# A change to a kernel

A Trainium2 kernel in raw Bass. Each change is traced through the code before it is run; then its result is given, and at the end why.

## The inputs

The reference program's inputs, by name, type and shape:

~~~text
L0_attn_x: float32 [16, 256, 128]
L0_attn_W_qkv: float32 [384, 128]
L0_attn_W_out: float32 [128, 128]
L0_ffn_centroids: float32 [16, 128]
L0_ffn_expert_biases: float32 [16]
L0_ffn_Wr: float32 [16, 128, 128]
L0_ffn_br: float32 [16, 128]
L0_ffn_Ws: float32 [2, 128, 128]
L0_ffn_bs: float32 [2, 128]
L1_attn_ln_gamma: float32 [128]
L1_attn_ln_beta: float32 [128]
L1_attn_w_qkv: float32 [128, 3072]
L1_attn_w_out: float32 [1024, 128]
L1_ffn_w1_w: float32 [512, 128]
L1_ffn_w1_s: float32 [512]
L1_ffn_w2_w: float32 [512, 128]
L1_ffn_w2_s: float32 [512]
L1_ffn_h1_w: float32 [512, 512]
L1_ffn_h1_s: float32 [512]
L1_ffn_h2_w: float32 [512, 512]
L1_ffn_h2_s: float32 [512]
L1_ffn_w3_w: float32 [128, 512]
L1_ffn_w3_s: float32 [128]
~~~

## The kernel

This version passes the check below. Parts that the changes do not touch are left out, as marked.

~~~python
import concourse.bass as bass
from concourse import mybir
from contextlib import ExitStack
def block_kernel(nc, x, w, const, out):
    F32 = mybir.dt.float32
    U32 = mybir.dt.uint32
    ALU = mybir.AluOpType
    ACT = mybir.ActivationFunctionType
    AX = mybir.AxisListType
    P = 128
    SEQS, LEN, E = x.shape
    T = LEN // P
    EPS = 1e-5
    LA_GROUPS, LA_PER_GROUP, LA_D = 4, 4, 8
    LA_HEADS = LA_GROUPS * LA_PER_GROUP
    EXPERTS, PER_BANK = 16, 4
    UNITS_B = T * EXPERTS // PER_BANK
    HEADS, D = 16, 64
    PAIRS = HEADS // 2
    INNER = HEADS * D
    BLK = 512
# ... lines 22 to 27 stand in the diff
        def sb(name, shape, dt=F32):
            return ctx.enter_context(nc.sbuf_tensor(name, shape, dt))
        def sem(name):
            return ctx.enter_context(nc.semaphore(name))
        X = sb("X", [P, SEQS * T, E])
        XnT = sb("XnT", [P, SEQS * LEN])
        U = sb("U", [P, SEQS * T, E])
        xT = sb("xT", [P, 2, LEN])
        stat = sb("stat", [P, T, 6])
# ... lines 37 to 43 stand in the diff
        ident = sb("ident", [P, P])
        tri = sb("tri", [P, P])
        hm = sb("hm", [P, LA_PER_GROUP])
        gm = sb("gm", [P, LA_GROUPS])
        sm = sb("sm", [P, LA_HEADS, LA_D + 1])
        iota = sb("iota", [P, EXPERTS])
        half = sb("half", [2, P])
        rope = sb("rope", [P, T, 2, 2, D])
        la_qkv = sb("la_qkv", [P, 3 * E])
        la_out = sb("la_out", [P, E])
        centT = sb("centT", [P, EXPERTS])
        ebias = sb("ebias", [P, EXPERTS])
        WrT = sb("WrT", [P, EXPERTS * E])
        br = sb("br", [EXPERTS, E])
        WsT = sb("WsT", [P, 2, E])
        Wsh = sb("Wsh", [P, E])
        bs = sb("bs", [2, E])
        gb = sb("gb", [P, 2])
        w_qkv = sb("w_qkv", [P, 3 * INNER])
        w_out = sb("w_out", [P, PAIRS, E])
# ... lines 64 to 67 left out
        w3T = sb("w3T", [P, HID_T, E])
# ... lines 69 to 71 left out
        s3 = sb("s3", [P, E])
        WORK = 2 * (2 * PAIRS * LEN + T * INNER) + 3 * 2 * LEN * 2 + 2 * PAIRS * LEN + 6 * BLK + 8 * HEADS
        work = sb("work", [P, WORK])
        top = [0]
        def carve(*shape):
            n = 1
            for s in shape:
                n *= s
            a = work[:, top[0]:top[0] + n]
            top[0] += n
            assert top[0] <= WORK
            names = "abcde"[:len(shape)]
            if len(shape) > 1:
                a = a.rearrange(f"p ({' '.join(names)}) -> p {' '.join(names)}",
                                **{c: s for c, s in zip(names, shape)})
            return a
        bank = [ctx.enter_context(nc.psum_tensor(f"bank{b}", [P, BLK], F32)) for b in range(8)]
# ... lines 89 to 96 stand in the diff
        x_ready = [sem(f"x_ready{l}") for l in range(LAYERS)]
        a_qk, a_v = sem("a_qk"), sem("a_v")
        y_ready = [sem(f"y_ready{l}") for l in range(LAYERS)]
        n_stats = [sem(f"n_stats{r}") for r in range(5)]
        n_rstd = [sem(f"n_rstd{r}") for r in range(5)]
        n_yn = [sem(f"n_yn{r}") for r in range(5)]
        n_x = [sem(f"n_x{r}") for r in range(5)]
        n_xn = [sem(f"n_xn{r}") for r in range(5)]
        n_u = [sem(f"n_u{r}") for r in range(5)]
        n_tp = [sem(f"n_tp{r}") for r in range(5)]
        n_xnT = [sem(f"n_xnT{r}") for r in range(5)]
        v_chain = [sem(f"v_chain{r}") for r in range(5)]
        p_chain = [sem(f"p_chain{r}") for r in range(5)]
        def reached(count):
            return max(count, 0) if isinstance(count, int) else count
        def at_most_all(count):
            return min(count, SEQS) if isinstance(count, int) else count
        def wait_apart(eng, s, value, held, held_value):
            if not isinstance(value, int):
                eng.lower_val(value)
            eng.wait_ge(held, held_value)
            eng.wait_ge(s, value)
        def i_is(i, *ns):
            return isinstance(i, int) and i in ns
        class Chain:
            def __init__(self, eng, s, per_step):
                self.eng, self.s, self.n = eng, s, per_step
            def begin(self, i):
                self.i, self.k = i, 0
            def mark(self, ins):
                ins.then_inc(self.s, 1)
                self.k += 1
# ... lines 129 to 135 stand in the diff
            for i in range(peeled):
                step(i, i % 2)
            with eng.Fori(peeled // 2, SEQS // 2 - 1) as j:
                for p in range(2):
# ... lines 140 to 149 stand in the diff
            return (buf[:, bass.ds(i * T + t, 1), :] if not isinstance(i, int)
                    else buf[:, i * T + t:i * T + t + 1, :])
        def seq_cols(buf, i):
            return buf[:, bass.ds(i * LEN, LEN)] if not isinstance(i, int) else buf[:, i * LEN:(i + 1) * LEN]
        POST = [0, 1, 1, 1, 1]
        PRE = [1, 1, 2, 1, 0]
        ROUNDS = [a + b for a, b in zip(POST, PRE)]
        def norm_vector(dve, r, ch, y_of, y_count=1):
            def stats(i, k, src):
                for t in range(T):
                    ch.mark(nc.vector.bn_stats(stat[:, t, :], src(t)))
                ch.need_apart()
                for t in range(T):
                    ins = nc.vector.bn_aggr(mv[:, t, :], stat[:, t, :])
# ... lines 164 to 167 left out
            def post_apply(i, p):
                dve.wait_ge(n_rstd[r], i * ROUNDS[r] + 1)
                dve.wait_ge(n_x[r], reached(i))
                for t in range(T):
                    ins = nc.vector.tensor_scalar(yn[:, t, :], y_of(p)[:, t, :], mv[:, t, 0:1],
                                                  rstd[:, t:t + 1], ALU.subtract, ALU.mult)
                ins.then_inc(n_yn[r], 1)
            def pre_stats(k):
                def piece(i, p):
                    if k == 0:
                        if r:
                            dve.wait_ge(n_x[r], i + 1)
                        stats(i, k, lambda t: tile_of(X, i, t).rearrange("p a e -> p (a e)"))
# ... lines 181 to 184 left out
            def pre_apply(k):
                final = k == PRE[r] - 1
                def piece(i, p):
                    dve.wait_ge(n_rstd[r], i * ROUNDS[r] + POST[r] + k + 1)
# ... lines 189 to 192 left out
                    for t in range(T):
                        src = tile_of(X, i, t).rearrange("p a e -> p (a e)") if k == 0 else xa[:, t, :]
                        ins = nc.vector.tensor_scalar((xn if final else xa)[:, t, :], src, mv[:, t, 0:1],
                                                      rstd[:, t:t + 1], ALU.subtract, ALU.mult)
# ... lines 197 to 201 left out
            pieces = [post_stats, post_apply] if POST[r] else []
            for k in range(PRE[r]):
                pieces += [pre_stats(k), pre_apply(k)]
            return pieces
        def norm_marks(r):
            return T * ROUNDS[r] + (T if PRE[r] == 2 else 0)
        def norm_pool(pool, r, i, k):
# ... lines 209 to 215 stand in the diff
                nc.gpsimd.tensor_tensor(xs, xs, yn[:, :, :], ALU.add).then_inc(n_x[r], 1)
# ... lines 217 to 229 stand in the diff
            else:
                ins = nc.scalar.activation(seq_cols(XnT, i), NT, ACT.Copy)
            ins.then_inc(n_xnT[r], 1)
        def layer_begins(eng, l):
            eng.wait_ge(n_xnT[l], SEQS)
            if l == 1:
                eng.wait_ge(n_u[1], SEQS)
        def pool_xT(pool, l, i, p):
            last_use, per_seq = ((a_v, 1), (b_x, UNITS_B), (c_junit, JUNITS), (d_u, 2))[l]
            pool.wait_ge(last_use, reached(per_seq * (i - 1)))
            nc.gpsimd.tensor_copy(xT[:, p, :], seq_cols(XnT, i)).then_inc(x_ready[l], 1)
        top[0] = 0
        VA = LA_D + 1
        neg = carve(BLK)
        ex = carve(BLK)
        qk = carve(2, BLK)
        qblk = carve(2, LA_PER_GROUP, LEN)
        kblk = carve(2, LA_GROUPS, LEN)
# ... lines 248 to 254 left out
        o = carve(T, E)
        oT = carve(LEN)
        QKB, TB, NB = bank[1], bank[2], bank[3]
        KTB = TB[:, 256:256 + P]
        STB = TB[:, 256:256 + LA_HEADS * VA]
        SC = bank[4:8]
        N = NB[:, 0:T * LA_HEADS * VA]
        NH = N.rearrange("p (h c) -> p h c", c=VA)
        a_neg, a_exp, a_feat, a_qb, a_kb, a_va = (
            sem(n) for n in ("a_neg", "a_exp", "a_feat", "a_qb", "a_kb", "a_va"))
        a_s, a_m = sem("a_s"), sem("a_m")
        a_kt, a_ktok, a_sg, a_state = (sem(n) for n in ("a_kt", "a_ktok", "a_sg", "a_state"))
        a_nd, a_den, a_rden, a_o, a_ot, a_oT = (
            sem(n) for n in ("a_nd", "a_den", "a_rden", "a_o", "a_ot", "a_oT"))
        G4 = LA_GROUPS
        UNITS_A = 2 * LA_GROUPS
        def la_qk_tensor(pe, i, p):
            pe.wait_ge(x_ready[LA], i + 1)
            pe.wait_ge(a_feat, reached(i))
            nc.tensor.matmul(QKB[:, 0:LEN], la_qkv[:, 0:E], xT[:, p, :], start=True, stop=True)
            nc.tensor.matmul(QKB[:, LEN:2 * LEN], la_qkv[:, E:2 * E], xT[:, p, :], start=True, stop=True)\
                .then_inc(a_qk, 1)
        def la_v_tensor(pe, i, p):
            pe.wait_ge(x_ready[LA], i + 1)
            pe.wait_ge(a_state, reached(i))
            for t in range(T):
                ins = nc.tensor.matmul(TB[:, t * E:(t + 1) * E], xT[:, p, t * P:(t + 1) * P],
                                       la_qkv[:, 2 * E:3 * E], start=True, stop=True)
            ins.then_inc(a_v, 1)
        def la_feat_vector(dve, i, p, part):
            if part == 0:
# ... lines 286 to 288 left out
            else:
                dve.wait_ge(a_exp, i + 1)
                dve.wait_ge(a_nd, reached(G4 * (i - 1)))
                nc.vector.scalar_tensor_tensor(qk[:, p, :], QKB[:, :], 0.0, ex, ALU.max, ALU.add)\
# ... lines 293 to 303 left out
        def la_blocks_scalar(act, i, p):
# ... lines 305 to 309 left out
            for g in range(LA_GROUPS):
                nc.scalar.activation(kblk[:, p, g, :], qk[:, p, LEN:2 * LEN], ACT.Copy, scale=gm[:, g:g + 1])\
# ... lines 312 to 321 left out
        def la_mask_vector(dve, i, g, t):
            u = 2 * g + t
            tri4 = tri[:, :].rearrange("p (o l) -> p o l", o=1).to_broadcast([P, LA_PER_GROUP, P])
            dve.wait_ge(a_s, UNITS_A * i + u + 1)
            dve.wait_ge(a_nd, reached(G4 * i + g - 1))
            nc.vector.tensor_tensor(at[:, u % 4, :, :], SC[u % 4][:, :].rearrange("p (j l) -> p j l", j=LA_PER_GROUP),
                                    tri4, ALU.mult).then_inc(a_m, 1)
        def la_ktok_tensor(pe, i, p):
            pe.wait_ge(a_va, i + 1)
            pe.wait_ge(a_oT, reached(i - 1))
            pe.wait_ge(a_feat, i + 1)
            nc.tensor.transpose(KTB, qk[:, p, LEN:LEN + P], ident[:, :]).then_inc(a_kt, 1)
        def la_ktok_scalar(act, i):
            act.wait_ge(a_kt, i + 1)
            act.wait_ge(a_sg, reached(i))
            nc.scalar.activation(ktok, KTB, ACT.Copy).then_inc(a_ktok, 1)
# ... lines 338 to 340 left out
        def la_state_vector(dve, i):
            dve.wait_ge(a_sg, i + 1)
            dve.wait_ge(a_nd, reached(G4 * i))
            nc.vector.tensor_tensor(state, STB, sm[:, :, :].rearrange("p h c -> p (h c)"), ALU.mult)\
# ... lines 345 to 361 left out
        def la_divide_vector(dve, i):
# ... lines 363 to 368 left out
            nc.vector.tensor_tensor(
                o.rearrange("p t (h c) -> p (t h) c", c=LA_D), NH[:, :, 0:LA_D],
                rden.rearrange("p (h c) -> p h c", c=1).to_broadcast([P, T * LA_HEADS, LA_D]), ALU.mult)\
                .then_inc(a_o, 1)
        def la_turn_tensor(pe, i):
            pe.wait_ge(a_o, i + 1)
            pe.wait_ge(a_state, at_most_all(i + 2))
            pe.wait_ge(a_va, at_most_all(i + 3))
            for t in range(T):
                ins = nc.tensor.transpose(TB[:, t * P:(t + 1) * P], o[:, t, :], ident[:, :])
            ins.then_inc(a_ot, 1)
        def la_turn_scalar(act, i):
            act.wait_ge(a_ot, i + 1)
            act.wait_ge(y_ready[LA], reached(i))
# ... lines 383 to 392 stand in the diff
        t8 = carve(T, 8)
        ixf = carve(T, 2)
        nm = carve(T)
        ez = carve(T, EXPERTS)
        zs = carve(T)
        e2 = carve(T, 2)
        rz = carve(T)
        g2 = carve(T, 2)
        oh = carve(2, T, EXPERTS)
# ... lines 402 to 407 stand in the diff
        b_z, b_nm, b_e, b_g, b_gt, b_gs, b_sh, b_acc = (
# ... lines 409 to 414 stand in the diff
            for t in range(T):
                ins = nc.tensor.matmul(RB[:, t * EXPERTS:(t + 1) * EXPERTS], xT[:, p, t * P:(t + 1) * P],
                                       centT[:, :], start=True, stop=True)
            ins.then_inc(b_z, 1)
        def moe_gates_tensor(pe, i, p):
            pe.wait_ge(b_g, i + 1)
            for t in range(T):
                ins = nc.tensor.transpose(RB[0:EXPERTS, 256 + t * P:256 + (t + 1) * P], gates[:, p, t, :],
                                          ident[:, :])
            ins.then_inc(b_gt, 1)
        MOE_ROUTER_MARKS = 13
        def moe_router_vector(dve, ch, i, p, part):
            if part == 0:
                dve.wait_ge(b_z, i + 1)
                bias = ebias[:, :].rearrange("p (o e) -> p o e", o=1).to_broadcast([P, T, EXPERTS])
                dve.wait_ge(b_e, reached(i))
                ch.mark(nc.vector.tensor_tensor(zr, RB[:, 0:T * EXPERTS].rearrange("p (t e) -> p t e", t=T),
                                                bias, ALU.add))
                ch.need_apart()
                for t in range(T):
                    ch.mark(nc.vector.max(t8[:, t, :], zr[:, t, :]))
                ch.need_apart()
                nc.vector.tensor_scalar(nm, t8[:, :, 0], -1.0, None, ALU.mult).then_inc(b_nm, 1)
                for t in range(T):
                    ch.mark(nc.vector.max_index(ix8[:, t, :], t8[:, t, :], zr[:, t, :]))
                ch.need()
                ch.mark(nc.vector.tensor_copy(ixf, ix8[:, :, 0:2]))
                return
            dve.wait_ge(b_e, i + 1)
            ch.mark(nc.vector.reciprocal(rz, zs))
            ch.need()
            for t in range(T):
                ch.mark(nc.vector.tensor_scalar(g2[:, t, :], e2[:, t, :], rz[:, t:t + 1], None, ALU.mult))
            ch.need()
            for t in range(T):
                for k in range(2):
                    ch.mark(nc.vector.tensor_scalar(oh[:, k, t, :], iota[:, :], ixf[:, t, k:k + 1],
                                                    g2[:, t, k:k + 1], ALU.is_equal, ALU.mult))
            ch.need()
            dve.wait_ge(b_gt, reached(i - 1))
            nc.vector.tensor_tensor(gates[:, p, :, :], oh[:, 0, :, :], oh[:, 1, :, :], ALU.add).then_inc(b_g, 1)
# ... lines 456 to 464 left out
        def moe_gates_scalar(act, i, p):
            act.wait_ge(b_gt, i + 1)
            act.wait_ge(b_sh, reached(i - 1))
# ... lines 468 to 474 stand in the diff
                nc.tensor.matmul(o, gT[:, p, t * P:(t + 1) * P], br[:, :], start=False, stop=False)
                ins = nc.tensor.matmul(o, half[:, :], bs[:, :], start=False, stop=True)
# ... lines 477 to 484 stand in the diff
        def moe_start_vector(dve, i, p):
            dve.wait_ge(b_sh, i + 1)
            for t in range(T):
                nc.vector.tensor_tensor(acc[:, p, t, :], SHB[:, t * E:(t + 1) * E],
                                        tile_of(U, i, t).rearrange("p a e -> p (a e)"), ALU.add)\
                    .then_inc(b_acc, 1)
        def moe_units_vector(dve, i, p, b, half_):
            if half_ == 0:
                for t in range(T):
                    dve.wait_ge(b_x, i * UNITS_B + b * T + t + 1)
            for k in range(half_ * PER_BANK // 2, (half_ + 1) * PER_BANK // 2):
# ... lines 496 to 508 stand in the diff
        V = carve(2, T, INNER)
        pr = carve(2, T, LEN)
        pn = carve(2, T, LEN)
        pT = carve(2, T, LEN)
        oTs = carve(2, PAIRS, LEN)
        rc = carve(2, BLK)
        rs_ = carve(2, BLK)
        rq = carve(2, BLK)
# ... lines 517 to 519 left out
        SB_, PB, OB, JB = bank[1:3], bank[3:5], bank[5], bank[6:8]
        c_s, c_max, c_exp, c_rec, c_pn, c_t, c_pte, c_v, c_oe = (
            sem(n) for n in ("c_s", "c_max", "c_exp", "c_rec", "c_pn", "c_t", "c_pte", "c_v", "c_oe"))
        c_junit = sem("c_junit")
        c_jv = sem("c_jv")
        c_js = sem("c_js")
        c_mul = sem("c_mul")
        c_rope = sem("c_rope")
# ... lines 528 to 535 left out
        place = {u: k for k, u in enumerate(order)}
# ... lines 537 to 540 left out
        def sa_unit_tensor(pe, i, p, unit):
# ... lines 542 to 548 left out
            if kind == "turn":
                pe.wait_ge(c_rope, i * ROPES + 4 * t + b + 1)
                for q in range(4):
                    ins = nc.tensor.transpose(bank_[:, q * P:(q + 1) * P], rq[:, b % 2, q * P:(q + 1) * P],
                                              ident[:, :])
            else:
                if k == 0:
                    pe.wait_ge(x_ready[SA], i + 1)
                ins = nc.tensor.matmul(bank_[:, :], xT[:, p, t * P:(t + 1) * P], w_qkv[:, b * BLK:(b + 1) * BLK],
                                       start=True, stop=True)
            ins.then_inc(c_junit, 1)
        def sa_unit_vector(dve, i, p, unit):
# ... lines 561 to 571 left out
            dst = [a[:, b % 2, :].rearrange("p (h s d) -> p h s d", s=2, d=D // 2) for a in (rc, rs_)]
            nc.vector.tensor_tensor(dst[0], src, table(0), ALU.mult)
            nc.vector.tensor_tensor(dst[1], src[:, :, ::-1, :], table(1), ALU.mult).then_inc(c_jv, 1)
        def sa_unit_pool(pool, i, p, unit):
# ... lines 576 to 581 left out
            back = 0 if b >= 2 or t > 0 else 1
            pool.wait_ge(c_junit, reached((i - back) * JUNITS + place[before] + 1))
            nc.gpsimd.tensor_tensor(rq[:, b % 2, :], rc[:, b % 2, :], rs_[:, b % 2, :], ALU.add)\
                .then_inc(c_rope, 1)
        def sa_unit_scalar(act, i, p, unit):
# ... lines 587 to 592 left out
            if kind == "v":
                dst = V[:, p, t, (b - 4) * BLK:(b - 3) * BLK]
                src = bank_[:, :]
            else:
                dst = (QT if b < 2 else KT)[:, p, 4 * (b % 2):4 * (b % 2) + 4, t * P:(t + 1) * P]
                src = bank_[:, :].rearrange("p (q l) -> p q l", q=4)
            nc.scalar.activation(dst, src, ACT.Copy).then_inc(c_js, 1)
# ... lines 600 to 609 left out
        def sa_max_vector(dve, i, h):
# ... lines 611 to 614 left out
            nc.vector.tensor_reduce(nmax[:, h, :], SB_[h % 2][:, :].rearrange("p (t k) -> p t k", t=T),
                                    AX.X, ALU.max, negate=True).then_inc(c_max, 1)
# ... lines 617 to 659 left out
        def sa_pv_scalar(act, i, p, h):
            act.wait_ge(c_v, i * HEADS + h + 1)
            act.wait_ge(y_ready[SA], reached(i - 1))
            nc.scalar.activation(oTs[:, p, h // 2, :], OB[:, 0:LEN], ACT.Copy).then_inc(c_oe, 1)
        def sa_out_tensor(pe, i, p):
            pe.wait_ge(c_oe, (i + 1) * PAIRS)
            pe.wait_ge(n_xnT[3], reached(i))
# ... lines 667 to 682 left out
        tg = carve(2, 2, LEN)
        gg = carve(2, 2, LEN)
        hT = carve(2, HID_T, LEN)
        f1 = carve(HID_T, LEN)
        f2 = carve(HID_T, LEN)
        yf = carve(2, T, E)
        GB, UB = (bank[1], bank[3]), (bank[2], bank[4])
        HB = bank[5:7]
        d_g, d_u, d_tanh, d_gg, d_h, d_m1, d_a1, d_m2, d_a2, d_y = (
            sem(n) for n in ("d_g", "d_u", "d_tanh", "d_gg", "d_h", "d_m1", "d_a1", "d_m2", "d_a2", "d_y"))
        def ffn_in_tensor(pe, i, p):
            pe.wait_ge(x_ready[FFN], i + 1)
            for m in range(2):
                for banks, wT, done, empty in ((GB, w1T, d_g, d_gg), (UB, w2T, d_u, d_h)):
                    pe.wait_ge(empty, reached(2 * (i - 1) + m + 1))
                    for k in range(2):
                        ob = 2 * m + k
                        ins = nc.tensor.matmul(banks[m][:, k * LEN:(k + 1) * LEN], wT[:, ob * P:(ob + 1) * P],
                                               xT[:, p, :], start=True, stop=True)
                    ins.then_inc(done, 1)
        def ffn_in_scalar(act, i):
            for m in range(2):
                act.wait_ge(d_g, 2 * i + m + 1)
                act.wait_ge(d_gg, reached(2 * (i - 1) + m + 1))
                for k in range(2):
                    ob = 2 * m + k
                    ins = nc.scalar.activation(tg[:, m, k, :], GB[m][:, k * LEN:(k + 1) * LEN], ACT.Tanh,
                                               scale=s1h[:, ob:ob + 1])
                ins.then_inc(d_tanh, 1)
        def ffn_in_vector(dve, i, p):
            for m in range(2):
                dve.wait_ge(d_tanh, 2 * i + m + 1)
                dve.wait_ge(d_h, reached(2 * (i - 1) + m + 1))
                nc.vector.scalar_tensor_tensor(gg[:, m, :, :].rearrange("p k l -> p (k l)"),
                                               tg[:, m, :, :].rearrange("p k l -> p (k l)"), 1.0, GB[m][:, :],
                                               ALU.add, ALU.mult).then_inc(d_gg, 1)
# ... lines 719 to 722 left out
                for k in range(2):
                    ob = 2 * m + k
                    ins = nc.vector.scalar_tensor_tensor(hT[:, p, ob, :], UB[m][:, k * LEN:(k + 1) * LEN],
                                                         s12[:, ob:ob + 1], gg[:, m, k, :], ALU.mult, ALU.mult)
                ins.then_inc(d_h, 1)
        def ffn_product(pe, src, wT, written, emptied, base):
            for m in range(2):
                pe.wait_ge(emptied, reached(base + m + 1))
                for k in range(2):
                    ob = 2 * m + k
                    for kb in range(HID_T):
                        ins = nc.tensor.matmul(HB[m][:, k * LEN:(k + 1) * LEN],
                                               wT[:, kb, ob * P:(ob + 1) * P], src[:, kb, :],
                                               start=(kb == 0), stop=(kb == HID_T - 1))
                ins.then_inc(written, 1)
        block = ctx.enter_context(nc.Block())
        @block.sync
# ... lines 740 to 753 stand in the diff
                sp.dma_start(dst, src).then_inc(s_w[MOE], 16)
            for dst, src in ((gb[:, 0:1], w["L1_attn_ln_gamma"]), (gb[:, 1:2], w["L1_attn_ln_beta"]),
                             (w_qkv[:, :], w["L1_attn_w_qkv"]),
                             (w_out[:, :, :], w["L1_attn_w_out"].rearrange("(q p) e -> p q e", p=P))):
                sp.dma_start(dst, src).then_inc(s_w[SA], 16)
            for dst, src in ((w1T[:, :], w["L1_ffn_w1_w"]), (w2T[:, :], w["L1_ffn_w2_w"]),
# ... lines 760 to 763 left out
                             (s3[:, :], w["L1_ffn_w3_s"].to_broadcast([P, E]))):
                sp.dma_start(dst, src).then_inc(s_w[FFN], 16)
            with sp.Fori(0, SEQS) as i:
                sp.wait_ge(n_x[4], i + 1)
                sp.dma_start(ov[:, bass.ds(i * T, T), :], X[:, bass.ds(i * T, T), :]).then_inc(s_out, 16)
            sp.wait_ge(s_out, 16 * SEQS)
        @block.gpsimd
# ... lines 771 to 783 stand in the diff
                    norm_pool(pool, 1, i - LA_LAG, 1)
            over_sequences(pool, la_step, 4)
            for i in range(SEQS - LA_LAG, SEQS):
                for k in range(ROUNDS[1]):
                    norm_pool(pool, 1, i, k)
            layer_begins(pool, MOE)
            pool_xT(pool, MOE, 0, 0)
# ... lines 791 to 796 stand in the diff
            over_sequences(pool, moe_step)
            for k in range(ROUNDS[2]):
                norm_pool(pool, 2, SEQS - 1, k)
# ... lines 800 to 803 left out
            def sa_step(i, p):
                more = not (i_is(i, SEQS - 1))
                if more:
                    pool_xT(pool, SA, i + 1, 1 - p)
                for h in range(HEADS):
                    if more:
                        for u in slots[h]:
                            sa_unit_pool(pool, i + 1, 1 - p, u)
                    if h in SA_ROUND_SLOTS and not (i_is(i, 0)):
                        norm_pool(pool, 3, i - 1, SA_ROUND_SLOTS.index(h))
            over_sequences(pool, sa_step)
            for k in range(ROUNDS[3]):
                norm_pool(pool, 3, SEQS - 1, k)
            layer_begins(pool, FFN)
            pool_xT(pool, FFN, 0, 0)
            def ffn_step(i, p):
                if not (i_is(i, SEQS - 1)):
                    pool_xT(pool, FFN, i + 1, 1 - p)
                if not (i_is(i, 0)):
                    norm_pool(pool, 4, i - 1, 0)
            over_sequences(pool, ffn_step)
            norm_pool(pool, 4, SEQS - 1, 0)
        @block.vector
        def _(dve):
            chains = [Chain(dve, v_chain[r], n) for r, n in enumerate(
                (norm_marks(0), norm_marks(1), norm_marks(2), norm_marks(3), norm_marks(4)))]
            def run_piece(r, pieces, k, i, p):
                ch = chains[r]
                if k == 0:
                    ch.begin(i)
                pieces[k](i, p)
# ... lines 835 to 844 stand in the diff
            def la_step(i, p):
                more, live = not i_is(i, SEQS - 1, SEQS), not i_is(i, SEQS)
                for g in range(LA_GROUPS):
# ... lines 848 to 853 left out
                    if g == 1 and more:
                        la_feat_vector(dve, i + 1, 1 - p, 0)
                    if not i_is(i, 0, 1):
                        run_piece(1, n1, g, i - LA_LAG, p)
                    if live:
                        la_mask_vector(dve, i, g, 1)
                    if g == 2 and more:
# ... lines 861 to 863 left out
            for k in range(len(n1)):
                run_piece(1, n1, k, SEQS - 1, 1)
            layer_begins(dve, MOE)
            dve.wait_ge(s_w[MOE], 16 * 6)
            nc.vector.tensor_tensor(Wsh[:, :], WsT[:, 0, :], WsT[:, 1, :], ALU.add).then_inc(s_wsh, 1)
            dve.wait_ge(s_wsh, 1)
            nc.vector.tensor_scalar(Wsh[:, :], Wsh[:, :], 0.5, None, ALU.mult).then_inc(s_wsh, 1)
            rch = Chain(dve, b_rch, MOE_ROUTER_MARKS)
            rch.begin(0)
# ... lines 873 to 889 stand in the diff
            layer_begins(dve, SA)
            for u in order:
                sa_unit_vector(dve, 0, 0, u)
            n3 = norm_vector(dve, 3, chains[3], lambda p: Yt)
# ... lines 894 to 899 left out
            def sa_step(i, p):
                for h in range(HEADS):
# ... lines 902 to 905 left out
                    if h in SA_PIECE_SLOTS and not i_is(i, 0):
                        run_piece(3, n3, SA_PIECE_SLOTS.index(h), i - 1, 1 - p)
# ... lines 908 to 910 left out
            for k in range(len(n3)):
                run_piece(3, n3, k, SEQS - 1, 1)
            layer_begins(dve, FFN)
            dve.wait_ge(s_w[FFN], 16 * 7)
            nc.vector.tensor_scalar(s1h[:, :], fs[:, 0, :], 0.5, None, ALU.mult).then_inc(s_fs, 1)
            dve.wait_ge(s_fs, 1)
            nc.vector.tensor_tensor(s12[:, :], s1h[:, :], fs[:, 1, :], ALU.mult).then_inc(s_fs, 1)
            dve.wait_ge(s_fs, 2)
            ffn_in_vector(dve, 0, 0)
            n4 = norm_vector(dve, 4, chains[4], lambda p: yf[:, p, :, :])
            def ffn_step(i, p):
                if not (i_is(i, 0)):
                    for k in range(len(n4)):
                        run_piece(4, n4, k, i - 1, 1 - p)
# ... lines 925 to 927 left out
                nc.vector.tensor_tensor(
                    yf[:, p, :, :], Yt,
                    s3[:, :].rearrange("p (o e) -> p o e", o=1).to_broadcast([P, T, E]), ALU.mult)\
                    .then_inc(y_ready[FFN], 1)
            over_sequences(dve, ffn_step)
            for k in range(len(n4)):
# ... lines 934 to 940 stand in the diff
            la_blocks_scalar(act, 0, 0)
            la_ktok_scalar(act, 0)
            def la_step(i, p):
                more = not i_is(i, SEQS - 1, SEQS)
                if more:
                    la_exp_scalar(act, i + 1)
                    la_v_scalar(act, i + 1, 1 - p)
                if not i_is(i, 0):
# ... lines 949 to 965 stand in the diff
                    norm_scalar(act, 2, i - 2)
                if not i_is(i, SEQS - 1, SEQS):
                    moe_gates_scalar(act, i + 1, 1 - p)
            over_sequences(act, moe_step, 4)
            moe_step(SEQS, 0)
            norm_scalar(act, 2, SEQS - 1)
# ... lines 972 to 986 left out
            def sa_step(i, p):
                for h in range(HEADS):
                    sa_slot(i, p, h)
                    if h == SA_NORM_SLOT and not i_is(i, 0):
                        norm_scalar(act, 3, i - 1)
# ... lines 992 to 994 left out
            norm_scalar(act, 3, SEQS - 1)
# ... lines 996 to 998 left out
            def gelu(i, product, dst, written, done):
                for m in range(2):
                    act.wait_ge(written, 2 * i + m + 1)
                    for k in range(2):
                        ob = 2 * m + k
                        ins = nc.scalar.activation(dst[:, ob, :], HB[m][:, k * LEN:(k + 1) * LEN], ACT.Gelu,
                                                   scale=fs[:, 2 + product, ob:ob + 1])
# ... lines 1006 to 1010 left out
                    ffn_in_scalar(act, i + 1)
                act.wait_ge(d_y, reached(i))
                gelu(i, 1, f2, d_m2, d_a2)
# ... lines 1014 to 1021 stand in the diff
            la_ktok_tensor(pe, 0, 0)
            def la_step(i, p):
                more, live = not i_is(i, SEQS - 1, SEQS), not i_is(i, SEQS)
                for g in range(LA_GROUPS):
# ... lines 1026 to 1033 left out
                        la_sums_tensor(pe, i, p, g - 1)
                    if g == 0 and not i_is(i, 0):
                        la_sums_tensor(pe, i - 1, 1 - p, LA_GROUPS - 1)
                    if g == 0 and more:
# ... lines 1038 to 1052 stand in the diff
            moe_router_tensor(pe, 0, 0)
            moe_gates_tensor(pe, 0, 0)
            moe_shared_tensor(pe, 0, 0)
            def moe_step(i, p):
                more = not i_is(i, SEQS - 1)
                for u in range(UNITS_B):
                    moe_unit_tensor(pe, i, p, u)
                    if u == 3 and more:
                        moe_router_tensor(pe, i + 1, 1 - p)
                    if u == 5 and not i_is(i, 0, 1):
                        norm_tensor(pe, 2, i - 2)
                if more:
# ... lines 1065 to 1067 left out
            norm_tensor(pe, 2, SEQS - 2)
            norm_tensor(pe, 2, SEQS - 1)
# ... lines 1070 to 1087 left out
            def sa_step(i, p):
                for h in range(HEADS):
                    sa_slot(i, p, h)
                    if h == SA_NORM_SLOT and not i_is(i, 0):
                        norm_tensor(pe, 3, i - 1)
# ... lines 1093 to 1095 left out
            norm_tensor(pe, 3, SEQS - 1)
# ... lines 1097 to 1152 left out
    both = np.stack([cs * f(64 ** -0.5), cs], 1)
    c["rope"] = both.reshape(2, 128, 2, 2, 64).transpose(1, 0, 2, 3, 4)
    return c
def kernel(**inputs):
# ... lines 1157 to 1170 left out
    const = {n: given(n, a) for n, a in _constants(np).items()}
# ... lines 1172 to 1176 left out
~~~

## The check

Each version is built for the chip and then run in the instruction-level simulator with its race detector on. The run must end, and the outputs must be finite and agree with the reference within bounds. A version can fail by a data race, a semaphore race, a deadlock, NaN or inf, wrong values, a read of memory that it has not written, or a refusal by the build. The simulator fills memory that was never written with NaN and refuses most reads of bytes that still belong to an earlier tile.

## Change 1, to the kernel above

~~~diff
--- before.py
+++ after.py
@@ -22,6 +22,8 @@
     BLOCKS = 3 * INNER // BLK
     HID_T = 512 // P
     LAYERS = 4
+    CHUNKS = 4
+    CHUNK = SEQS * T // CHUNKS
     LA, MOE, SA, FFN = range(LAYERS)
     ctx = ExitStack()
     with ctx:
@@ -37,7 +39,7 @@
         mv = sb("mv", [P, T, 2])
         ve = sb("ve", [P, T])
         rstd = sb("rstd", [P, T])
-        nhalf = sb("nhalf", [P, T])
+        nhalf = sb("nhalf", [P, CHUNK])
         yn = sb("yn", [P, T, E])
         xa = sb("xa", [P, T, E])
         xn = sb("xn", [P, T, E])
@@ -89,8 +91,8 @@
         Y = bank[0]
         Yt = Y[:, 0:T * E].rearrange("p (t e) -> p t e", t=T)
         NT = Y[:, 256:256 + LEN]
-        s_x = sem("s_x")
-        s_const = sem("s_const")
+        s_x = [sem(f"s_x{c}") for c in range(CHUNKS)]
+        s_ident, s_const = sem("s_ident"), sem("s_const")
         s_w = [sem(f"s_w{l}") for l in range(LAYERS)]
         s_out = sem("s_out")
         s_nhalf, s_va, s_wsh, s_fs, b_rch = (sem(n) for n in ("s_nhalf", "s_va", "s_wsh", "s_fs", "b_rch"))
@@ -129,7 +131,7 @@
             def need(self, back=0):
                 self.eng.wait_ge(self.s, reached(self.i * self.n + self.k - back))
             def need_apart(self):
-                wait_apart(self.eng, self.s, self.i * self.n + self.k, s_x, 64)
+                wait_apart(self.eng, self.s, self.i * self.n + self.k, s_x[0], 16)
             def end(self):
                 assert self.k == self.n, (self.k, self.n)
         def over_sequences(eng, step, peeled=2):
@@ -140,10 +142,6 @@
                     step(eng.snap(j * 2 + p), p)
             step(SEQS - 2, 0)
             step(SEQS - 1, 1)
-        def over_all(eng, step):
-            step(0)
-            with eng.Fori(1, SEQS) as i:
-                step(i)
         def seq_tiles(buf, i):
             return buf[:, bass.ds(i * T, T), :] if not isinstance(i, int) else buf[:, i * T:(i + 1) * T, :]
         def tile_of(buf, i, t):
@@ -209,7 +207,7 @@
             wait_apart(pool, n_stats[r], i * ROUNDS[r] + k + 1, s_nhalf, 1)
             nc.gpsimd.tensor_scalar(ve[:, :], mv[:, :, 1], EPS, None, ALU.add).then_inc(p_chain[r], 1)
             pool.wait_ge(p_chain[r], i * ROUNDS[r] + k + 1)
-            nc.gpsimd.tensor_tensor(rstd[:, :], ve[:, :], nhalf[:, :], ALU.pow).then_inc(n_rstd[r], 1)
+            nc.gpsimd.tensor_tensor(rstd[:, :], ve[:, :], nhalf[:, 0:T], ALU.pow).then_inc(n_rstd[r], 1)
             if k == 0 and POST[r]:
                 pool.wait_ge(n_yn[r], i + 1)
                 xs = seq_tiles(X, i)
@@ -217,13 +215,13 @@
             if k == ROUNDS[r] - 1 and r == 1:
                 pool.wait_ge(n_xn[r], i + 1)
                 nc.gpsimd.tensor_copy(seq_tiles(U, i), xn[:, :, :]).then_inc(n_u[r], 1)
-        def norm_tensor(pe, r, i):
+        def norm_tensor(pe, r, i, NT=NT):
             pe.wait_ge(n_xn[r], i + 1)
             pe.wait_ge(n_xnT[r], reached(i))
             for t in range(T):
                 ins = nc.tensor.transpose(NT[:, t * P:(t + 1) * P], xn[:, t, :], ident[:, :])
             ins.then_inc(n_tp[r], 1)
-        def norm_scalar(act, r, i):
+        def norm_scalar(act, r, i, NT=NT):
             act.wait_ge(n_tp[r], i + 1)
             if r == 2:
                 ins = nc.scalar.activation(seq_cols(XnT, i), NT, ACT.Identity, bias=gb[:, 1:2], scale=gb[:, 0:1])
@@ -383,10 +381,59 @@
             nc.scalar.activation(oT, TB[:, 0:LEN], ACT.Copy).then_inc(a_oT, 1)
         def la_out_tensor(pe, i):
             pe.wait_ge(a_oT, i + 1)
-            pe.wait_ge(n_xnT[1], reached(i))
+            pe.wait_ge(n_yn[1], reached(i))
             for t in range(T):
                 ins = nc.tensor.matmul(Yt[:, t, :], oT[:, t * P:(t + 1) * P], la_out[:, :], start=True, stop=True)
             ins.then_inc(y_ready[LA], 1)
+        zstat = carve(2, CHUNK, 6)
+        zmv = carve(2, CHUNK, 2)
+        zve = carve(2, CHUNK)
+        zrstd = carve(2, CHUNK)
+        zxn = carve(2, CHUNK, E)
+        ZB = bank[4:8]
+        z_chain, z_stats, z_ve, z_rstd, z_xn, z_tp, z_xnT = (
+            sem(n) for n in ("z_chain", "z_stats", "z_ve", "z_rstd", "z_xn", "z_tp", "z_xnT"))
+        def first_stats_vector(dve, c):
+            dve.wait_ge(s_x[c], 16)
+            if c >= 2:
+                dve.wait_ge(z_rstd, c - 1)
+            for k in range(CHUNK):
+                nc.vector.bn_stats(zstat[:, c % 2, k, :], X[:, c * CHUNK + k, :]).then_inc(z_chain, 1)
+            dve.wait_ge(z_chain, CHUNK * (c + 1))
+            for k in range(CHUNK):
+                ins = nc.vector.bn_aggr(zmv[:, c % 2, k, :], zstat[:, c % 2, k, :])
+            ins.then_inc(z_stats, 1)
+        def first_apply_vector(dve, c):
+            dve.wait_ge(z_rstd, c + 1)
+            if c >= 2:
+                dve.wait_ge(z_tp, c - 1)
+            for k in range(CHUNK):
+                ins = nc.vector.tensor_scalar(zxn[:, c % 2, k, :], X[:, c * CHUNK + k, :],
+                                              zmv[:, c % 2, k, 0:1], zrstd[:, c % 2, k:k + 1],
+                                              ALU.subtract, ALU.mult)
+            ins.then_inc(z_xn, 1)
+        def first_rstd_pool(pool, c):
+            pool.wait_ge(z_stats, c + 1)
+            nc.gpsimd.tensor_scalar(zve[:, c % 2, :], zmv[:, c % 2, :, 1], EPS, None, ALU.add).then_inc(z_ve, 1)
+            pool.wait_ge(z_ve, c + 1)
+            if c >= 2:
+                pool.wait_ge(z_xn, c - 1)
+            nc.gpsimd.tensor_tensor(zrstd[:, c % 2, :], zve[:, c % 2, :], nhalf[:, :], ALU.pow)\
+                .then_inc(z_rstd, 1)
+        def first_turn_tensor(pe, c):
+            pe.wait_ge(z_xn, c + 1)
+            if c >= 2:
+                pe.wait_ge(z_xnT, c - 1)
+            for k in range(CHUNK):
+                ins = nc.tensor.transpose(ZB[2 * (c % 2) + k // 4][:, k % 4 * P:(k % 4 + 1) * P],
+                                          zxn[:, c % 2, k, :], ident[:, :])
+            ins.then_inc(z_tp, 1)
+        def first_turn_scalar(act, c):
+            act.wait_ge(z_tp, c + 1)
+            for k in range(2):
+                ins = nc.scalar.activation(XnT[:, (2 * c + k) * BLK:(2 * c + k + 1) * BLK],
+                                           ZB[2 * (c % 2) + k][:, :], ACT.Copy)
+            ins.then_inc(z_xnT, 1)
         LA_LAG = 2
         top[0] = 0
         zr = carve(T, EXPERTS)
@@ -402,6 +449,8 @@
         gates = carve(2, T, EXPERTS)
         gT = carve(2, LEN)[0:EXPERTS, :, :]
         acc = carve(2, T, E)
+        tmp = carve(T, PER_BANK, E)
+        tsum = carve(T, E)
         ix8 = sb("ix8", [P, T, 8], U32)
         RB, SHB = bank[1], bank[2]
         XB = bank[3:7]
@@ -409,6 +458,10 @@
             sem(n) for n in ("b_z", "b_nm", "b_e", "b_g", "b_gt", "b_gs", "b_sh", "b_acc"))
         y_ready[MOE] = b_acc
         b_x = sem("b_x")
+        b_tmp, b_pair, b_tsum = sem("b_tmp"), sem("b_pair"), sem("b_tsum")
+        ACCS = 1 + EXPERTS - PER_BANK + 1
+        def added(i, e, t):
+            return (i * ACCS + 1 + e - PER_BANK) * T + t + 1
         def moe_router_tensor(pe, i, p):
             pe.wait_ge(x_ready[MOE], i + 1)
             pe.wait_ge(b_gs, reached(i))
@@ -468,7 +521,7 @@
             nc.scalar.activation(gT[:, p, :], RB[0:EXPERTS, 256:256 + LEN], ACT.Copy).then_inc(b_gs, 1)
         def moe_shared_tensor(pe, i, p):
             pe.wait_ge(b_gs, i + 1)
-            pe.wait_ge(b_acc, reached(i * T * (EXPERTS + 1) - T * EXPERTS))
+            pe.wait_ge(b_acc, reached((i - 1) * T * ACCS + T))
             for t in range(T):
                 o = SHB[:, t * E:(t + 1) * E]
                 nc.tensor.matmul(o, xT[:, p, t * P:(t + 1) * P], Wsh[:, :], start=True, stop=False)
@@ -477,8 +530,11 @@
             ins.then_inc(b_sh, 1)
         def moe_unit_tensor(pe, i, p, u):
             t, b = u % T, u // T
-            back, e = (0, (b - 1) * PER_BANK - 1) if b >= 2 else (1, (b + 3) * PER_BANK - 1)
-            pe.wait_ge(b_acc, reached((i - back) * T * (EXPERTS + 1) + T * (e + 1) + t + 1))
+            if b == 2:
+                pe.wait_ge(b_tmp, 2 * i + t + 1)
+            else:
+                block, back = ((2, 1), (3, 1), None, (1, 0))[b]
+                pe.wait_ge(b_acc, reached(added(i - back, (block + 1) * PER_BANK - 1, t)))
             ins = nc.tensor.matmul(XB[u % 4][:, :], xT[:, p, t * P:(t + 1) * P], WrT[:, b * BLK:(b + 1) * BLK],
                                    start=True, stop=True)
             ins.then_inc(b_x, 1)
@@ -496,13 +552,33 @@
                 e = b * PER_BANK + k
                 for t in range(T):
                     u = b * T + t
-                    dve.wait_ge(b_acc, reached(i * T * (EXPERTS + 1) + T * (e + 1) + t - 1))
+                    dve.wait_ge(b_acc, reached(added(i, e - 1, t)))
                     ins = nc.vector.scalar_tensor_tensor(
                         acc[:, p, t, :], XB[u % 4][:, k * E:(k + 1) * E], gates[:, p, t, e:e + 1],
                         acc[:, p, t, :], ALU.mult, ALU.add)
                     ins.then_inc(b_acc, 1)
-        MOE_SLOTS = (("norm", 0), ("router", 0), ("norm", 1), ("router", 1),
-                     ("norm", 2), ("norm", 3), ("norm", 4), ("norm", 5))
+        def moe_block_scalar(act, i, p):
+            for t in range(T):
+                act.wait_ge(b_x, i * UNITS_B + t + 1)
+                if t == 0:
+                    act.wait_ge(b_tsum, reached(i))
+                for e in range(PER_BANK):
+                    ins = nc.scalar.activation(tmp[:, t, e, :], XB[t][:, e * E:(e + 1) * E], ACT.Copy,
+                                               scale=gates[:, p, t, e:e + 1])
+                ins.then_inc(b_tmp, 1)
+        def moe_block_pool(pool, i):
+            pool.wait_ge(b_tmp, 2 * i + 2)
+            nc.gpsimd.tensor_tensor(tmp[:, :, 0:2, :], tmp[:, :, 0:2, :], tmp[:, :, 2:4, :], ALU.add)\
+                .then_inc(b_pair, 1)
+            pool.wait_ge(b_pair, i + 1)
+            pool.wait_ge(b_acc, reached(i * T * ACCS))
+            nc.gpsimd.tensor_tensor(tsum, tmp[:, :, 0, :], tmp[:, :, 1, :], ALU.add).then_inc(b_tsum, 1)
+        def moe_end_vector(dve, i, p):
+            dve.wait_ge(b_tsum, i + 1)
+            dve.wait_ge(b_acc, (i + 1) * T * ACCS - T)
+            nc.vector.tensor_tensor(acc[:, p, :, :], acc[:, p, :, :], tsum, ALU.add).then_inc(b_acc, T)
+        MOE_SLOTS = ((("norm", 0),), (("router", 0), ("norm", 1)), (("norm", 2),), (("router", 1), ("norm", 3)),
+                     (("norm", 4),), (("norm", 5),))
         top[0] = 0
         QT = carve(2, PAIRS, LEN)
         KT = carve(2, PAIRS, LEN)
@@ -740,14 +816,16 @@
         def _(sp):
             xv = x.rearrange("b (t p) e -> p (b t) e", p=P)
             ov = out.rearrange("b (t p) e -> p (b t) e", p=P)
-            sp.dma_start(X[:, 0:8, :], xv[:, 0:8, :]).then_inc(s_x, 16)
-            for name, dst in (("ident", ident), ("tri", tri), ("hm", hm), ("gm", gm), ("sm", sm), ("iota", iota),
+            for c in range(CHUNKS):
+                part = slice(c * CHUNK, (c + 1) * CHUNK)
+                sp.dma_start(X[:, part, :], xv[:, part, :]).then_inc(s_x[c], 16)
+                if c == 0:
+                    sp.dma_start(ident[:, :], const["ident"]).then_inc(s_ident, 16)
+            for name, dst in (("tri", tri), ("hm", hm), ("gm", gm), ("sm", sm), ("iota", iota),
                               ("half", half), ("rope", rope)):
                 sp.dma_start(dst[:], const[name]).then_inc(s_const, 16)
             sp.dma_start(la_qkv[:, :], w["L0_attn_W_qkv"]).then_inc(s_w[LA], 16)
             sp.dma_start(la_out[:, :], w["L0_attn_W_out"]).then_inc(s_w[LA], 16)
-            for c in range(1, 4):
-                sp.dma_start(X[:, 8 * c:8 * c + 8, :], xv[:, 8 * c:8 * c + 8, :]).then_inc(s_x, 16)
             for dst, src in ((centT[:, :], w["L0_ffn_centroids"]), (WrT[:, :], w["L0_ffn_Wr"]),
                              (br[:, :], w["L0_ffn_br"]), (WsT[:, :, :], w["L0_ffn_Ws"]), (bs[:, :], w["L0_ffn_bs"]),
                              (ebias[:, :], w["L0_ffn_expert_biases"].to_broadcast([P, EXPERTS]))):
@@ -771,13 +849,16 @@
         def _(pool):
             nc.gpsimd.memset(nhalf[:, :], -0.5).then_inc(s_nhalf, 1)
             pool.wait_ge(s_nhalf, 1)
-            over_all(pool, lambda i: norm_pool(pool, 0, i, 0))
-            pool.wait_ge(n_xnT[0], SEQS)
+            for c in range(CHUNKS):
+                first_rstd_pool(pool, c)
+            pool.wait_ge(z_xnT, 1)
             pool_xT(pool, LA, 0, 0)
             pool_xT(pool, LA, 1, 1)
             def la_step(i, p):
                 if not i_is(i, 0, 1):
                     norm_pool(pool, 1, i - LA_LAG, 0)
+                if i_is(i, 0):
+                    pool.wait_ge(z_xnT, CHUNKS)
                 if not i_is(i, SEQS - 2, SEQS - 1):
                     pool_xT(pool, LA, i + 2, p)
                 if not i_is(i, 0, 1):
@@ -791,6 +872,7 @@
             def moe_step(i, p):
                 if not (i_is(i, SEQS - 1)):
                     pool_xT(pool, MOE, i + 1, 1 - p)
+                moe_block_pool(pool, i)
                 if not (i_is(i, 0)):
                     for k in range(ROUNDS[2]):
                         norm_pool(pool, 2, i - 1, k)
@@ -835,10 +917,12 @@
                 if k == len(pieces) - 1:
                     ch.end()
             nc.vector.memset(va_all, 1.0).then_inc(s_va, 1)
-            pieces = norm_vector(dve, 0, chains[0], None)
-            dve.wait_ge(s_x, 64)
-            over_all(dve, lambda i: [run_piece(0, pieces, k, i, 0) for k in range(len(pieces))])
-            dve.wait_ge(s_const, 16 * 8)
+            first_stats_vector(dve, 0)
+            for c in range(CHUNKS):
+                if c < CHUNKS - 1:
+                    first_stats_vector(dve, c + 1)
+                first_apply_vector(dve, c)
+            dve.wait_ge(s_const, 16 * 7)
             for part in range(2):
                 la_feat_vector(dve, 0, 0, part)
             n1 = norm_vector(dve, 1, chains[1], lambda p: Yt)
@@ -873,17 +957,19 @@
             for part in range(2):
                 moe_router_vector(dve, rch, 0, 0, part)
             rch.end()
-            n2 = norm_vector(dve, 2, chains[2], lambda p: acc[:, p, :, :], T * (EXPERTS + 1))
+            n2 = norm_vector(dve, 2, chains[2], lambda p: acc[:, p, :, :], T * ACCS)
             def moe_step(i, p):
                 moe_start_vector(dve, i, p)
-                for slot, (what, part) in enumerate(MOE_SLOTS):
-                    moe_units_vector(dve, i, p, slot // 2, slot % 2)
-                    if what == "norm" and not i_is(i, 0):
-                        run_piece(2, n2, part, i - 1, 1 - p)
-                    if what == "router" and not i_is(i, SEQS - 1):
-                        if part == 0:
-                            rch.begin(i + 1)
-                        moe_router_vector(dve, rch, i + 1, 1 - p, part)
+                for slot, works in enumerate(MOE_SLOTS):
+                    moe_units_vector(dve, i, p, 1 + slot // 2, slot % 2)
+                    for what, part in works:
+                        if what == "norm" and not i_is(i, 0):
+                            run_piece(2, n2, part, i - 1, 1 - p)
+                        if what == "router" and not i_is(i, SEQS - 1):
+                            if part == 0:
+                                rch.begin(i + 1)
+                            moe_router_vector(dve, rch, i + 1, 1 - p, part)
+                moe_end_vector(dve, i, p)
             over_sequences(dve, moe_step)
             for k in range(len(n2)):
                 run_piece(2, n2, k, SEQS - 1, 1)
@@ -934,7 +1020,8 @@
                 run_piece(4, n4, k, SEQS - 1, 1)
         @block.scalar
         def _(act):
-            over_all(act, lambda i: norm_scalar(act, 0, i))
+            for c in range(CHUNKS):
+                first_turn_scalar(act, c)
             act.wait_ge(s_va, 1)
             la_exp_scalar(act, 0)
             la_v_scalar(act, 0, 0)
@@ -949,17 +1036,20 @@
                     la_turn_scalar(act, i - 1)
                 if more:
                     la_blocks_scalar(act, i + 1, 1 - p)
+                if not i_is(i, 0, 1):
+                    norm_scalar(act, 1, i - LA_LAG, TB[:, 0:LEN])
+                if more:
                     la_ktok_scalar(act, i + 1)
-                if not i_is(i, 0, 1):
-                    norm_scalar(act, 1, i - LA_LAG)
             over_sequences(act, la_step, 4)
             la_step(SEQS, 0)
-            norm_scalar(act, 1, SEQS - 1)
+            norm_scalar(act, 1, SEQS - 1, TB[:, 0:LEN])
             layer_begins(act, MOE)
             act.wait_ge(s_w[SA], 16 * 4)
             moe_router_scalar(act, 0, 0)
             moe_gates_scalar(act, 0, 0)
             def moe_step(i, p):
+                if not i_is(i, SEQS):
+                    moe_block_scalar(act, i, p)
                 if not i_is(i, SEQS - 1, SEQS):
                     moe_router_scalar(act, i + 1, 1 - p)
                 if not i_is(i, 0, 1):
@@ -1014,8 +1104,10 @@
             over_sequences(act, ffn_step)
         @block.tensor
         def _(pe):
-            pe.wait_ge(s_const, 16 * 8)
-            over_all(pe, lambda i: norm_tensor(pe, 0, i))
+            pe.wait_ge(s_ident, 16)
+            for c in range(CHUNKS):
+                first_turn_tensor(pe, c)
+            pe.wait_ge(z_xnT, CHUNKS)
             pe.wait_ge(s_w[LA], 32)
             la_qk_tensor(pe, 0, 0)
             la_v_tensor(pe, 0, 0)
@@ -1038,15 +1130,16 @@
                         la_qk_tensor(pe, i + 1, 1 - p)
                     if g == 1 and more:
                         la_v_tensor(pe, i + 1, 1 - p)
-                    if g == 3 and more:
-                        la_ktok_tensor(pe, i + 1, 1 - p)
-                if not i_is(i, 0, 1):
-                    norm_tensor(pe, 1, i - LA_LAG)
                 if not i_is(i, 0):
                     la_out_tensor(pe, i - 1)
+                if more:
+                    la_ktok_tensor(pe, i + 1, 1 - p)
+                if not i_is(i, 0, 1):
+                    pe.wait_ge(a_oT, reached(i - 1))
+                    norm_tensor(pe, 1, i - LA_LAG, TB)
             over_sequences(pe, la_step, 4)
             la_step(SEQS, 0)
-            norm_tensor(pe, 1, SEQS - 1)
+            norm_tensor(pe, 1, SEQS - 1, TB)
             layer_begins(pe, MOE)
             pe.wait_ge(s_w[MOE], 16 * 6)
             pe.wait_ge(s_wsh, 2)
~~~

### Trace

1. Hunks in diff order.
- CHUNKS=4, CHUNK=SEQS*T/4. The old DMAs cover 4×8 tiles, so with T=2, SEQS=16 and CHUNK=8.
- `nhalf` becomes [P,8]. `s_x` becomes four semaphores and `s_ident` is new. `need_apart` holds on `s_x[0]`, and `over_all` goes.
- `norm_pool` slices `nhalf`. `norm_tensor` and `norm_scalar` take an `NT` argument.
- `la_out_tensor` waits on `n_yn[1]` instead of `n_xnT[1]`.
- New z buffers, ZB = banks 4..7, z semaphores and the first_* functions.
- MOE: `tmp`, `tsum`, ACCS, expert block 0 moved to Scalar and Pool, new `b_acc` counts, new slots.
- sync: DMA order, `s_const` now 7 transfers.
- Pool, Vector, Scalar and Tensor: new prelude. The LA norm transpose moves to TB (bank 2), and `la_ktok_tensor` moves behind `la_out_tensor`.

2. Space. The z carves add 96+32+16+16+2048 = 2208 words to the LA area. `tmp` and `tsum` add 1280 to the MOE area. WORK is 12288+3072+4096+3072+128 = 22656 words, and the visible LA carves are about 7000, so growth is small. `nhalf` grows by 24 bytes per partition. This closes.

3. First phase, Vector. c=0: `wait_ge(s_x[0],16)`, eight bn_stats, `z_chain` 8, then bn_aggr, `z_stats` 1. Then stats(1), apply(0), stats(2), and so on. Does stats(2) overwrite `zstat[0]` too early? It waits for `z_rstd` ≥ 1, which follows `z_stats` 1, posted by the last aggr of chunk 0. `zmv[0]` is read by Pool before `z_rstd` 1, and by apply(0), issued before chunk 2's bn_stats, so Vector's wait for `z_chain` 24 ahead of the bn_aggr covers that read. apply(2) waits for `z_tp` ≥ 1 before rewriting `zxn[0]`. Pool's pow for c=2 waits for `z_xn` ≥ 1 before rewriting `zrstd[0]`. All operands are SBUF for Pool, with shapes [P,8].

4. First phase, Tensor and Scalar. c=0 writes banks 4 and 5, c=1 writes 6 and 7, and c=2 waits for `z_xnT` ≥ 1. Scalar copies two banks to XnT columns 0..1023 for c=0, which are sequences 0..3. Pool's `wait_ge(z_xnT, 1)` covers `pool_xT` 0 and 1. Sequence 2 is preceded by `wait_ge(z_xnT, CHUNKS)`. Tensor waits for `z_xnT` 4 before scores can use SC, the same banks. This holds.

5. Constants. Tensor now waits only for `s_ident`. Vector waits for `s_const` 112 = 16·7 before `la_feat_vector`. Tensor needs `half` only in MOE, behind Vector results. `tri`, `sm`, `iota` and `rope` are Vector operands. Scalar's `gm` copy reads `qk`, produced after Vector's wait. Its opening waits are left out, but `a_feat` is the semaphore that announces `qk`.

6. Y bank. `la_out_tensor(i-1)` in step i waits for `n_yn[1]` ≥ i-1, which is `post_apply` of sequence i-2 finished. Vector does that at g=1 of its step i. The layer-1 transposed norm no longer uses bank 0, so no Scalar read remains there in the LA phase. No cycle appears.

7. MOE counts. Start adds 2, twelve experts add 24, end adds T=2: 28 = T·ACCS. `added(i,4,0)` = 28i+3, the first expert increment, and `added(i,3,t)` = 28i+t+1, the start. Bank reuse: b=0 waits for block 2 of i-1, b=1 for block 3 of i-1, b=2 for `b_tmp` 2i+t+1, b=3 for block 1 of i. Banks are XB[u%4], so each wait names the previous reader. `moe_shared_tensor(i)` waits for 28(i-1)+2, the start of i-1.

8. MOE buffers. `tmp` is rewritten after `b_tsum` ≥ i. `tsum` is rewritten after `b_acc` ≥ 28i, so end(i-1) has read it. Pool's second add waits for `b_pair`. Scalar's `gates` read follows `b_x`, issued after Tensor's wait on `b_g`. The gates rewrite for i+2 comes on Vector after `moe_end_vector(i)`, which waits for `b_tsum` i+1. One doubt is `.then_inc(b_acc, T)` with 2: the Trainium skill's constraint list gives compute semaphores an increment of 1, but shows no refusal of 2. Later waits are ≥ and tolerate the jump. It stays a small risk.

9. MOE progress, step i. Scalar block(i) needs units 0 and 1 and `b_tsum` i from Pool's previous step. Tensor unit 4 needs `b_tmp` 2i+1. Pool block(i) needs end(i-1). Vector's end(i) needs Pool block(i), which precedes Pool's norms. No cycle.

10. LA, bank TB, steady step, say i=5. Scalar: turn(4), blocks(6), norm(3), ktok(6). Tensor: v(6), turn(4), out(4), ktok(6), norm(3). Can ktok and norm deadlock? Tensor's norm waits for `n_xn[1]`, `n_xnT[1]` and `a_oT`, none behind Scalar's ktok. No.

11. Who protects Scalar's read of TB in norm(3) from the next writes? In step 6, `la_v_tensor(7)` waits for `a_state` ≥ 7. State 6 needs its STB product, which needs `a_ktok` 7, posted by Scalar after norm(3) in its queue. The call site of the STB product is left out, but the product consumes `ktok`. turn(5) follows `a_state` 7 too. The steady state closes through ktok.

12. The last steps. Step 14: Scalar does norm(12), ktok(15), so `a_ktok` 16 covers norm(12). Step 15: `more` is false, so Scalar does turn(14) and norm(13) and no ktok. Its only increment after reading TB for norm(13) is `n_xnT[1]` to 14. Tensor does out(14), then the transposes of norm(13).

13. Step 16 on Tensor: sums(15, g=3), then turn(15), which writes `TB[:, t * P:(t + 1) * P]`, the columns Scalar reads in norm(13). Turn must precede out(15), because that waits for `a_oT` 16. Its waits are `a_o` ≥ 16, `a_state` ≥ at_most_all(17) = 16 and `a_va` ≥ at_most_all(18) = 16. The last two were met by sequence 15's work, before norm(13).

14. Can `a_o` 16 carry the order? It comes from Vector's divide(15), which consumes NB, filled by Tensor from Vector's masked scores. Scalar's inputs for sequence 15 were made in step 14. To carry norm(13), some wait must name `n_xnT[1]` ≥ 14. The printed ones are `norm_tensor(14)` at the end of step 16, the final `norm_tensor(15)` and `layer_begins`, all after turn(15). The added `a_oT` wait stands behind turn(15) and asks only 15. The opening lines of `la_divide_vector` and some norm lines are left out; no printed line supplies the edge.

15. So Tensor's write of bank 2 is unordered against Scalar's read of the same bytes. The Trainium skill's PSUM page calls a TensorE write against a ScalarE access of one bank and quadrant a collision. In practice the read may finish earlier, but only by timing.

16. The rest of TB: `norm_tensor(14)` waits for `n_xnT[1]` ≥ 14, and follows out(15), so turn(15) has been read. The final norm(15) waits for 15. The MOE use of bank 2 follows `layer_begins`.

17. Weighing: the missing edge at the drained tail is the one firm finding, and a detector that follows semaphores should report it. The increment by 2 is a lesser doubt. The forecast is a data race on bank 2 between Tensor's turn(15) and Scalar's norm(13), unless an unseen line orders them.

Verdict before the run: it fails with a data race (chance of passing: 30 in 100).

### Result

The version failed with a data race.

~~~text
PsumBankConflict: PSUM bank conflict (core 0): PE WRITE(bank2) and the earlier Activation READ(bank2) both use PSUM bank 2, partitions 0-31, and nothing orders them: the earlier instruction is Activation instruction #213 and engine PE is only synchronized with Activation instructions through #212.
Prior Instruction I-4562 : ACT Activation wait:S[n_tp1]>=14 out=[dt.float32@XnT_set+3328:[[4096, 128], [1, 256]]] in=[dt.float32@bank2_set:[[512, 128], [1, 256]], 0, 1, 0] func=ActivationFunctionType.Copy  update:S[n_xnT1]++1
Current Instruction I-6913 :  PE Matmult wait:S[a_va]>=16 out=[dt.float32@bank2_set:[[512, 128], [1, 128]]] in=[dt.float32@ident_set:[[128, 128], [1, 128]], dt.float32@work_set+9104:[[22656, 128], [1, 128]]] start_tensor_calc=True stop_tensor_calc=True is_transpose=True tile_size=(128, 128) tile_position=(0, 0) 
~~~

## Trying a fix

Steps 12 to 15 found this race. I-4562 is Scalar's norm(13), since 3328 = 13·256, posting `n_xnT[1]` 14; I-6913 is turn(15), waiting for `a_va` 16. The turn of i needs `n_xnT[1]` ≥ i-1 before its first write of bank 2.

~~~diff
--- before.py
+++ after.py
@@ -373,4 +373,5 @@
             pe.wait_ge(a_state, at_most_all(i + 2))
             pe.wait_ge(a_va, at_most_all(i + 3))
+            pe.wait_ge(n_xnT[1], reached(i - 1))
             for t in range(T):
                 ins = nc.tensor.transpose(TB[:, t * P:(t + 1) * P], o[:, t, :], ident[:, :])
~~~

Turn(15) now waits for `n_xnT[1]` 14, the end of Scalar's norm(13). The wait cannot close a cycle: Tensor transposes norm(i-2) in step i, Scalar copies it there, and turn(i) comes in step i+1. Early counts clamp to 0, and only Scalar posts this semaphore. No space is added. The remaining risk is a later fault that this race hid, such as one in MOE with its increment of 2 or in left-out lines. Chance of passing: 79 in 100.

The patched version passed the check.

The pass confirms that the added wait cures the reported fault; it was not run on a chip. It gives up only an overlap that was unsafe, and in the steady state it likely repeats order that ktok already brings. The forecast's "turn(i) comes in step i+1" rests, for Tensor, on a left-out call site, though Scalar's printed `la_turn_scalar(act, i - 1)` agrees. No other printed place needs the same mend.

## Why change 1 failed

The deciding rule, from the message and the Trainium skill's PSUM page, is that accesses by two engines to one bank and quadrant need an order. In the starting kernel the layer-1 norm read `NT` in bank 0, so `la_turn_tensor` had no conflict with it.

On a chip (not run) an overlap would raise `PSUM_COLLISION` and corrupt data. Without overlap, a read that ends first is unharmed, but a write that lands first replaces columns still to be read, so harm depends on timing.

The trace in hindsight. The forecast was right. Step 12 decided it, and steps 13 to 15 name the exact pair reported. Step 13's claim that `a_state` 16 was met "before norm(13)" and step 11's closing through the STB product rest on left-out call sites. Step 14 also leaned on left-out opening lines of `la_divide_vector`; the message settles that they carry no edge. The second doubt, `.then_inc(b_acc, T)` with 2, is also in the patched version, which passed, so neither build nor simulator refuses it; the chip is not run.

To carry over. When a PSUM read moves into a bank that another engine rewrites, find the wait that orders each later write after it, then repeat this for the drained last iterations, where clamped counts and skipped `more` work can drop the edge that held in the steady state.
